# A change to a kernel

A Trainium2 kernel in raw Bass. Each change is traced through the code before it is run; then its result is given, and at the end why.

## The inputs

From the reference program:

~~~python
kernel_name = 'mk_adaln_d1_jaxref_r8_23ed2e'
~~~

The reference program's inputs, by name, type and shape:

~~~text
L0_attn_x: float32 [2, 1024, 256]
L0_attn_Wq: float32 [256, 256]
L0_attn_Wk: float32 [256, 256]
L0_attn_Wv: float32 [256, 256]
L0_attn_Wo: float32 [256, 256]
L0_attn_Wg1: float32 [256, 16]
L0_attn_Wg2: float32 [16, 256]
L0_attn_norm_weight: float32 [256]
L0_ffn_gate_w: float32 [16, 256]
L0_ffn_expert_gate_up: float32 [16, 352, 256]
L0_ffn_expert_down: float32 [16, 256, 176]
L0_ffn_shared_gate_up: float32 [1408, 256]
L0_ffn_shared_down: float32 [256, 704]
L0_ffn_shared_gate_vec: float32 [1, 256]
L0_c: float32 [2, 256]
L0_wmod: float32 [256, 1536]
~~~

## The kernel

This version passes the check below. Parts that the changes do not touch are left out, as marked.

~~~python
from contextlib import ExitStack
import numpy as np
import concourse.bass as bass
from concourse import mybir
F32 = mybir.dt.float32
I32 = mybir.dt.int32
U32 = mybir.dt.uint32
BF16 = mybir.dt.bfloat16
F32R = mybir.dt.float32r
ALU = mybir.AluOpType
ACT = mybir.ActivationFunctionType
AX = mybir.AxisListType
P = 128
B, N, D = 2, 1024, 256
H, HD = 16, 16
KC = D // P
NCH = N // P
NT = B * NCH
# ... lines 19 to 24 left out
E, TOPK = 16, 4
I_E = 176
HC = I_E // 2
SI = 704
SM = -(-SI // P)
NQ = NT * TOPK
NJ = NT * TOPK + E
SHARED_T = 4
SHARED_STEPS = NT // SHARED_T
EARLY = SHARED_STEPS // 2
# ... lines 35 to 40 left out
def build(nc, x, Wq, Wk, Wv, Wo, Wg1, Wg2, norm_w, c, wmod, router_w, expert_gu, expert_d, shared_gu, shared_d,
          rope, decay, decay_q, decay_k, decay_s, state_mask, ident_in, out):
    h2_rows = nc.dram_tensor("h2_rows", [NT * P, D], F32, kind="Internal").ap()
    y_rows = nc.dram_tensor("y_rows", [(NQ + NJ) * P, D], F32, kind="Internal").ap()
    with ExitStack() as ctx, ExitStack() as attention, ExitStack() as routing:
# ... lines 46 to 53 left out
        ident = sb("ident", [P, P])
# ... lines 55 to 59 left out
        h2T = sb("h2T", [P, KC, NT * P])
# ... lines 61 to 64 left out
        score_bank = [ctx.enter_context(nc.psum_tensor(f"score_bank{g}", [P, HG, P], F32)) for g in range(HG)]
        a_bank = [ctx.enter_context(nc.psum_tensor(f"a_bank{b}", [P, 512], F32)) for b in range(B)]
        v_bank = ctx.enter_context(nc.psum_tensor("v_bank", [P, 512], F32))
        g_bank = ctx.enter_context(nc.psum_tensor("g_bank", [P, 512], F32))
# ... lines 69 to 85 left out
        rope_t = at("rope_t", [P, NCH, 2, HD])
# ... lines 87 to 126 left out
        ws_gu = sb("ws_gu", [P, KC, 2, SM * P])
        ws_d = sb("ws_d", [P, SM, D])
# ... lines 129 to 134 left out
        job_expert = sb("job_expert", [1, NJ], I32)
        token_of = sb("token_of", [P, NJ], I32)
        choice_of = sb("choice_of", [P, NJ], I32)
        s_silu = [sb(f"s_silu{i}", [P, 512]) for i in range(2)]
        s_up = [sb(f"s_up{i}", [P, 512]) for i in range(2)]
        s_hid = sb("s_hid", [P, SM, 512])
        acc = sb("acc", [P, EARLY * SHARED_T, D])
# ... lines 142 to 152 left out
        before = rt("before", [P, P], BF16)
# ... lines 154 to 170 left out
        job_ge = rt("job_ge", [1, NJ, E])
        job_sum = rt("job_sum", [1, NJ])
# ... lines 173 to 178 left out
        blk_hot = rt("blk_hot", [P, HOT, TOPK, 2, NJ], BF16)
        zero_b = rt("zero_b", [P, 2 * NJ], BF16)
        empty_row = rt("empty_row", [P, NJ])
        slot_high = rt("slot_high", [P, NJ])
        slot_num = rt("slot_num", [P, NJ])
        slot_empty = rt("slot_empty", [P, NJ])
        slot_tok = rt("slot_tok", [P, NJ])
        slot_tok_i = rt("slot_tok_i", [P, NJ], I32)
        slot_dst = rt("slot_dst", [P, NJ])
# ... lines 188 to 202 left out
        consts_in, w_mod_in, c_in, w_in_in = sem("consts_in"), sem("w_mod_in"), sem("c_in"), sem("w_in_in")
        c_silu_done, c_rows_done = sem("c_silu_done"), sem("c_rows_done")
        mod_cols_ready, mod_cols_done = sem("mod_cols_ready"), sem("mod_cols_done")
        mod_rows_ready, mod_rows_done = sem2("mod_rows_ready"), sem("mod_rows_done")
        gate_steps, mod_copied = sem("gate_steps"), sem("mod_copied")
        gb_steps = sem("gb_steps")
# ... lines 209 to 225 left out
        w_e_in, ws_in, w_r_in = sem("w_e_in"), sem("ws_in"), sem("w_r_in")
# ... lines 227 to 230 left out
        s_gu_ready, s_silu_done, s_hid_done, s_y_ready, s_y_done = (sem("s_gu_ready"), sem("s_silu_done"), sem("s_hid_done"),
# ... lines 232 to 236 left out
        hidT_ready, hidT_done, ye_ready, ye_done = sem("hidT_ready"), sem("hidT_done"), sem("ye_ready"), sem("ye_done")
# ... lines 238 to 252 left out
        def run_steps(eng, step):
            step(0, "a")
            step(1, "ab")
            with eng.Fori(2, NCH) as n:
                step(n, "abc")
            step(NCH, "bc")
            step(NCH + 1, "c")
        bank = [t[:, :, :].rearrange("p a t -> p (a t)") for t in score_bank] + [a_bank[0][:, :], v_bank[:, :], a_bank[1][:, :], g_bank[:, :]]
        w_gu_flat = w_gu[:, :, :, :].rearrange("p e k n -> p (e k n)")
        w_d_flat = w_d[:, :, :, :].rearrange("p e c n -> p (e c n)")
        ROUTE_BANK, COUNT_BANK = bank[4], bank[5]
# ... lines 264 to 267 left out
        late = range(EARLY, SHARED_STEPS)
        combined = [t for q in late for m in range(SHARED_T) for t in (q * SHARED_T + m, (q - EARLY) * SHARED_T + m)]
        finished = [t for q in late for t in [(q - EARLY) * SHARED_T + m for m in range(SHARED_T)] + [q * SHARED_T + m for m in range(SHARED_T)]]
# ... lines 271 to 279 left out
            eng.wait_ge(steps, n + 4)
            eng.tensor_tensor(g, gate_sgn[i][:, :], gate_max[i][:, :], ALU.mult).then_inc(steps, 1)
            eng.wait_ge(steps, n + 5)
        def run_jobs(eng, step):
            for s in range(4):
                step(0, s, "xghy"[0:s + 1])
            for u in range(4):
                step(1, u, "xghy")
            with eng.Fori(2, NJ // 4) as i:
                for u in range(4):
                    step(i, u, "xghy")
            for s in range(3):
                step(NJ // 4, s, "xghy"[s + 1:])
        block = ctx.enter_context(nc.Block())
# ... lines 294 to 300 stand in the diff
            sp.dma_start(rope_t[:, :, :, :], rope.rearrange("(j p) s d -> p j s d", p=P)).then_inc(consts_in, 16)
            sp.dma_start(decay_q_t[:, :, :], decay_q).then_inc(consts_in, 16)
            sp.dma_start(decay_k_t[:, :], decay_k).then_inc(consts_in, 16)
            sp.dma_start(decay_s_t[:, :, :], decay_s).then_inc(consts_in, 16)
            sp.dma_start(state_mask_t[:, :, :], state_mask).then_inc(consts_in, 16)
            sp.dma_start(norm_col[:, :], norm_w).then_inc(consts_in, 16)
            sp.dma_start(decay_t[:, :, :, :], decay).then_inc(consts_in, 16)
            sp.dma_start(w_gu[:, :, :, :], expert_gu.rearrange("e (k p) n -> p e k n", p=P)).then_inc(w_e_in, 16)
            sp.dma_start(w_r[:, :, :], router_w.rearrange("(k p) e -> p k e", p=P)).then_inc(w_r_in, 16)
            def store_h2(n):
                for b in range(B):
                    sp.wait_ge(h2_done[b], n)
                    sp.dma_start(h2_rows[bass.ds((n + (b * NCH - 1)) * P, P), :], h2[b][:, :]).then_inc(h2_stored[b], 16)
            with sp.Fori(1, NCH - 1) as n:
                store_h2(n)
            for b in range(B):
                sp.wait_ge(qkT_ready[b], NCH)
                sp.wait_ge(k_dec_done[b], NCH)
            sp.dma_start(ws_gu[:, :, :, :], shared_gu.rearrange("(k p) s n -> p k s n", p=P)).then_inc(ws_in, 16)
            sp.dma_start(ws_d[:, :, :], shared_d.rearrange("(m p) n -> p m n", p=P)).then_inc(ws_in, 16)
            store_h2(NCH - 1)
            store_h2(NCH)
            for b in range(B):
                sp.wait_ge(h2_stored[b], 16 * NCH)
                sp.wait_ge(h2T_done[b], NCH)
            sp.dma_start(w_d[:, :, :, :], expert_d.rearrange("e (c p) n -> p e c n", p=HC)).then_inc(w_e_in, 16)
            for i, t in enumerate(finished):
                sp.wait_ge(result_done, i + 1)
                sp.dma_start(out[t * P:(t + 1) * P, :], result[i % 2][:, :]).then_inc(stored[i % 2], 16)
            for u in range(2):
                sp.wait_ge(stored[u], 16 * (NT // 2))
        @block.scalar
        def _(act):
            act.dma_start(w_mod, wmod.rearrange("(k p) n -> p k n", p=P)).then_inc(w_mod_in, 16)
            for w, off in ((Wq, 0), (Wk, D), (Wv, 2 * D), (Wg1, 3 * D)):
# ... lines 336 to 342 stand in the diff
                for i in range(2):
                    last = act.copy(mod_rows[b][:, 2 * i:2 * i + 2, :], score_bank[2 * b + i][:, :, :].rearrange("p a t -> p (a t)").rearrange("p (i d) -> p i d", d=D))
                last.then_inc(mod_copied, 1)
            def modulate(b, n, parts):
                act.wait_ge(xT_ready[b], n + 1)
                if "b" not in parts:
                    act.wait_ge(mod_cols_done, 2)
                for k in range(KC):
                    last = act.activation(hT[b][:, k, :], a_bank[b][:, k * P:(k + 1) * P], ACT.Identity,
                                          bias=mod_cols[:, 0, k, b:b + 1], scale=mod_cols[:, 1, k, b:b + 1])
                last.then_inc(hT_done[b], 1)
            def silu_qk(b, n):
                act.wait_ge(qk_ready[b], n + 1)
                act.activation(qk[b][:, :, :], heads(a_bank[b][:, :]), ACT.Silu).then_inc(qk_done[b], 1)
# ... lines 357 to 371 left out
            def square(b, n):
                act.wait_ge(o_g_done[b], n)
                act.activation(o_sq[b][:, :, :], o_g[b][:, :, :], ACT.Square).then_inc(o_sq_done[b], 1)
            def copy_oT(b, n):
                act.wait_ge(oT_ready[b], n)
                if isinstance(n, int) and n == 1:
                    act.wait_ge(mod_cols_done, 3)
                for k in range(KC):
                    last = act.activation(oT[b][:, k, :], oT_bank[b][:, k * P:(k + 1) * P], ACT.Copy, scale=norm_half[:, k:k + 1])
                last.then_inc(oT_done[b], 1)
            def step(n, parts):
                if "a" in parts:
                    modulate(0, n, parts)
                if "c" in parts:
# ... lines 386 to 394 stand in the diff
                    gate_tanh(0, n)
                if "a" in parts:
                    silu_qk(1, n)
                if "b" in parts:
                    copy_o(0, n)
                    gate_tanh(1, n)
                    square(0, n)
                if "a" in parts:
                    copy_vg(0, n)
                if "c" in parts:
                    act.wait_ge(h2T_ready, n - 1)
                    for b in range(B):
                        act.copy(h2T[:, :, bass.ds((n + (b * NCH - 2)) * P, P)],
                                 h2T_bank[:, b * D:(b + 1) * D].rearrange("p (k t) -> p k t", k=KC)).then_inc(h2T_done[b], 1)
                if "b" in parts:
                    copy_o(1, n)
# ... lines 411 to 416 stand in the diff
                if "a" in parts:
                    copy_kT(0, n)
                    copy_qT(1, n)
                    copy_kT(1, n)
            run_steps(act, step)
            for b in range(B):
                act.wait_ge(h2_stored[b], 16 * NCH)
            act.wait_ge(logitsT_ready, 1)
            act.copy(logitsT[:, :, :], bank[7].rearrange("p (q t) -> p q t", t=P)).then_inc(logitsT_done, 1)
            act.wait_ge(gap_done, 1)
            act.activation(weight_e[:, :, :], gap[:, :, :], ACT.Exp)
            act.activation(shared_th[:, :], logits[:, :, E], ACT.Tanh, scale=0.5).then_inc(exp_done, 1)
            def shared_silu(q, m):
                i = q * SM + m
                act.wait_ge(s_gu_ready, i + 1)
                at_least(act, s_hid_done, i - 1)
                last = act.activation(s_silu[m % 2][:, :], bank[2 * (m % 2)], ACT.Silu)
                if q < EARLY:
                    last = act.copy(s_up[m % 2][:, :], bank[2 * (m % 2) + 1])
                last.then_inc(s_silu_done, 1)
            def job_step(i, u, parts):
                s = i * 4 + u
                if "x" in parts:
                    act.wait_ge(xeT_ready, s + 1)
                    at_least(act, gu_ready, s - 1)
                    act.copy(xeT[u % 2][:, :, :], bank[u % 2][:, 0:D].rearrange("p (k t) -> p k t", k=KC)).then_inc(xeT_done, 1)
                if "g" in parts:
                    act.wait_ge(gu_ready, s)
                    at_least(act, hid_done, s - 2)
                    act.activation(sg[(u + 1) % 2][:, :], bank[2 + (u + 1) % 2][:, 0:I_E], ACT.Silu).then_inc(sg_done, 1)
                if "y" in parts:
                    act.wait_ge(ye_ready, s - 2)
                    at_least(act, y_stored[(u + 1) % 4], (i + (u - 3) // 4) * 16)
                    act.copy(ys[(u + 1) % 4][:, :], bank[6 + (u + 1) % 2][:, 0:D]).then_inc(ye_done, 1)
            for q in range(EARLY):
                for m in range(SM):
# ... lines 453 to 455 left out
                for t in range(SHARED_T):
                    n = q * SHARED_T + t
                    act.wait_ge(s_y_ready, n + 1)
                    act.activation(acc[:, n, :], bank[6 + t % 2][:, 0:D], ACT.Copy, scale=shared_gate[:, n:n + 1]).then_inc(s_y_done, 1)
            run_jobs(act, job_step)
            for q in late:
                for m in range(SM):
                    shared_silu(q, m)
        @block.gpsimd
        def _(pool):
            pool.memset(half_neg[:, :], -0.5).then_inc(consts_set, 1)
            pool.memset(settle_from[:, :], 0.0).then_inc(consts_set, 1)
            for b in range(B):
                pool.memset(state[b][:, :, :], 0.0).then_inc(state_done[b], 1)
                pool.memset(rot[b][:, :, :, :], 0.0).then_inc(consts_set, 1)
                pool.memset(k_dec[b][:, :, :], 0.0).then_inc(consts_set, 1)
            pool.wait_ge(consts_set, 6)
            rstd_view = rstd1[:, :].rearrange("p (b j) -> p b j", b=B)
            def rstd(half):
                pool.wait_ge(ln1_steps, (half + 1) * (NT + 1))
                cols = slice(half * NCH // 2, (half + 1) * NCH // 2)
                pool.tensor_tensor(rstd_view[:, :, cols], rstd_view[:, :, cols],
# ... lines 478 to 483 stand in the diff
                settle_pool(4 + b)
                sin = rope_t[:, bass.ds(n, 1), 1, :]
                pool.tensor_tensor(rope_b[b][:, :, 0:half], qk[b][:, :, half:HD],
                                   sin[:, :, 0:half].to_broadcast([P, 2 * H, half]), ALU.mult)
                pool.tensor_tensor(rope_b[b][:, :, half:HD], qk[b][:, :, 0:half],
                                   sin[:, :, half:HD].to_broadcast([P, 2 * H, half]), ALU.mult).then_inc(rope_b_done[b], 1)
            def decay_keys(b, n):
                pool.wait_ge(rot_done[b], n + 1)
                at_least(pool, gate_state_ready[b], n)
                pool.tensor_tensor(k_dec[b][:, :, 0:HD], rot[b][:, 1, :, 0:HD],
                                   decay_k_t[:, :].unsqueeze(2).to_broadcast([P, H, HD]), ALU.mult).then_inc(k_dec_done[b], 1)
            def rms_norm(b, n):
                pool.wait_ge(ss_eps_done[b], n)
                pool.tensor_tensor(rms[b][:, :], ss_eps[b][:, :], half_neg[:, :], ALU.pow).then_inc(rms_done[b], 1)
            def second_norm(b, n):
                pool.wait_ge(var2_done[b], n)
                pool.tensor_tensor(rstd2[b][:, :], var2[b][:, :], half_neg[:, 0:1], ALU.pow).then_inc(rstd2_done[b], 1)
                pool.wait_ge(xn2_done[b], n)
                pool.tensor_tensor(h2_scaled[b][:, :], xn2[b][:, :], mod_rows[b][:, 2, :], ALU.mult).then_inc(h2_scaled_done[b], 1)
                pool.wait_ge(h2_scaled_done[b], n)
                pool.tensor_tensor(h2[b][:, :], h2_scaled[b][:, :], mod_rows[b][:, 1, :], ALU.add).then_inc(h2_done[b], 1)
            def step(n, parts):
                if "b" in parts:
                    for b in range(B):
                        pool.wait_ge(state_done[b], n)
                        pool.tensor_tensor(state_old[b][:, :, :], state[b][:, :, :], decay_s_t[:, :, :],
# ... lines 510 to 520 stand in the diff
                    decay_keys(0, n)
                    rope_sin(1, n)
                if "b" in parts:
                    rms_norm(0, n)
                if "a" in parts:
                    decay_keys(1, n)
                if "b" in parts:
                    rms_norm(1, n)
                if "c" in parts:
                    for b in range(B):
                        pool.wait_ge(h2_stored[b], (n - 1) * 16)
                    pool.wait_ge(h2T_ready, n - 1)
                if "b" in parts:
                    second_norm(0, n)
            run_steps(pool, step)
# ... lines 536 to 541 left out
            pool.iota(empty_row[:, :], [[P, NJ]], base=NQ * P + 1, channel_multiplier=1, allow_small_or_imprecise_dtypes=True).then_inc(iota_done, 1)
# ... lines 543 to 545 left out
            for q in range(EARLY):
                at_least(pool, s_y_ready, q * SHARED_T)
                for m in range(SM):
                    pool.wait_ge(s_silu_done, q * SM + m + 1)
                    pool.tensor_tensor(s_hid[:, m, :], s_silu[m % 2][:, :], s_up[m % 2][:, :], ALU.mult).then_inc(s_hid_done, 1)
# ... lines 551 to 555 left out
            def scatter_job(s, u):
                pool.wait_ge(ye_done, s + 1)
# ... lines 558 to 573 left out
            with pool.Fori(2, NJ // 4) as i:
                for u in range(4):
                    job_step(i, u)
            for s in range(NJ - 7, NJ):
                scatter_job(s, s % 4)
            for u in range(4):
                pool.wait_ge(y_stored[u], 16 * (NJ // 4))
# ... lines 581 to 584 left out
        def _(dve):
# ... lines 586 to 588 left out
                tiles = [b * NCH + half * NCH // 2 + j for b in range(B) for j in range(NCH // 2)]
                for t in tiles:
                    if t % 4 == 0:
                        dve.wait_ge(x_in[t // 4], 16)
                    dve.bn_stats(bn[:, t, :], x_all[:, t, :]).then_inc(ln1_steps, 1)
                dve.wait_ge(ln1_steps, half * (NT + 1) + NT // 2)
                for t in tiles:
                    dve.bn_aggr(mean_var[:, t, :], bn[:, t, :]).then_inc(ln1_steps, 1)
                dve.wait_ge(ln1_steps, half * (NT + 1) + NT)
                cols = slice(half * NCH // 2, (half + 1) * NCH // 2)
                dve.tensor_scalar(rstd1[:, :].rearrange("p (b j) -> p b j", b=B)[:, :, cols],
                                  mean_var[:, :, 1].rearrange("p (b j) -> p b j", b=B)[:, :, cols], LN_EPS, None, ALU.add).then_inc(ln1_steps, 1)
            statistics(0)
            dve.wait_ge(mod_cols_ready, 1)
            dve.tensor_copy(mod_cols[:, 0, :, :], a_bank[0][:, 0:KC * B].rearrange("p (k b) -> p k b", b=B)).then_inc(mod_cols_done, 1)
# ... lines 604 to 610 stand in the diff
                    dve.wait_ge(mod_copied, b + 1)
                    gate(dve, b, 0, 0, gate_steps)
                    dve.tensor_scalar(mod_rows[b][:, 2, :], mod_rows[b][:, 2, :], 1.0, None, ALU.add)
                    dve.tensor_tensor(w_og[b][:, :, :], w_o[:, :, :], mod_rows[b][:, 0, :].unsqueeze(1).to_broadcast([P, KC, D]),
                                      ALU.mult).then_inc(mod_rows_done, 1)
            def tile(b, n):
                return bass.ds(n + (b * NCH - 1), 1)
            def first_norm(n):
                for b in range(B):
                    at_least(dve, xT_ready[b], n)
                    t = bass.ds(n % NCH + b * NCH, 1)
                    dve.tensor_scalar(xn[b][:, :], x_all[:, t, :], mean_var[:, t, 0], rstd1[:, t],
                                      ALU.subtract, ALU.mult).then_inc(xn_done[b], 1)
            def rotate_cos(b, n):
                dve.wait_ge(qk_done[b], n + 1)
# ... lines 626 to 661 left out
            def normalize_output(b, n):
                dve.wait_ge(rms_done[b], n)
                dve.tensor_tensor(o_n[b][:, :, :], o_g[b][:, :, :], rms[b][:, :].unsqueeze(2).to_broadcast([P, H, HD]),
                                  ALU.mult).then_inc(o_n_done[b], 1)
# ... lines 666 to 670 left out
                dve.bn_stats(bn2[b][:, :], x_all[:, tile(b, n), :]).then_inc(ln2_steps[b], 1)
                dve.wait_ge(ln2_steps[b], n * 2 - 1)
                settle_dve(2 + b)
                dve.bn_aggr(mv2[b][:, :], bn2[b][:, :]).then_inc(ln2_steps[b], 1)
                dve.wait_ge(ln2_steps[b], n * 2)
                dve.tensor_scalar(var2[b][:, :], mv2[b][:, 1:2], LN_EPS, None, ALU.add).then_inc(var2_done[b], 1)
            def normalize_x2(b, n):
                dve.wait_ge(rstd2_done[b], n)
                dve.tensor_scalar(xn2[b][:, :], x_all[:, tile(b, n), :], mv2[b][:, 0:1], rstd2[b][:, 0:1],
                                  ALU.subtract, ALU.mult).then_inc(xn2_done[b], 1)
            def step(n, parts):
                if "b" in parts:
                    decay_queries(0, n)
                if "c" in parts:
                    add_residual(1, n - 1)
# ... lines 686 to 692 stand in the diff
                    mask_state(0, n)
                if "a" in parts:
                    rotate_sum(0, n)
                if "b" in parts:
                    decay_queries(1, n)
                if "c" in parts:
                    normalize_x2(1, n - 1)
                if "b" in parts:
                    mask_scores(1, n)
                    gate_output(0, n)
                if "a" in parts:
                    rotate_cos(1, n)
                if "b" in parts:
                    mean_square(0, n)
                if "a" in parts:
                    rotate_sum(1, n)
# ... lines 709 to 720 stand in the diff
                    normalize_x2(0, n)
            dve.wait_ge(rstd1_done, 1)
            first_norm(0)
            statistics(1)
            run_steps(dve, step)
            for b in range(B):
                dve.wait_ge(h2_stored[b], 16 * NCH)
            links = 0
            def link(instruction):
                nonlocal links
                links += 1
                instruction.then_inc(route, 1)
                dve.wait_ge(route, links)
            def per_choice(ap):
# ... lines 735 to 773 left out
            link(dve.tensor_tensor(job_ge[:, :, :], block_end[0:1, :].unsqueeze(1).to_broadcast([1, NJ, E]),
                                   iota_f[0:1, 0:NJ].unsqueeze(2).to_broadcast([1, NJ, E]), ALU.is_le))
# ... lines 776 to 781 left out
            def hot_rows(i, u):
                for k in range(TOPK):
                    q = i * (HOT * TOPK) + (u * TOPK + k)
                    dve.tensor_scalar(row_hot[:, u, k, :], iota_f[:, :], slot_row[:, bass.ds(q, 1)], None, ALU.is_equal)
                    last = dve.scalar_tensor_tensor(blk_hot[:, u, k, :, :], iota_f[:, 0:NJ].unsqueeze(1).to_broadcast([P, 2, NJ]),
                                                    slot_blk[:, bass.ds(q, 1)],
                                                    number[:, bass.ds(q, 1), :].rearrange("p q s -> p (q s)").unsqueeze(2).to_broadcast([P, 2, NJ]),
# ... lines 789 to 797 left out
            link(dve.tensor_scalar(slot_high[:, :], ROUTE_BANK[:, 0:NJ], float(1 << VB), None, ALU.mult))
            link(dve.tensor_tensor(slot_num[:, :], slot_high[:, :], ROUTE_BANK[:, NJ:2 * NJ], ALU.add))
            dve.tensor_scalar(slot_tok[:, :], slot_num[:, :], 1.0, 0.0, ALU.subtract, ALU.max)
            link(dve.scalar_tensor_tensor(slot_empty[:, :], slot_num[:, :], 0.0, empty_row[:, :], ALU.is_equal, ALU.mult))
            dve.scalar_tensor_tensor(slot_dst[:, :], slot_num[:, :], 1.0, slot_empty[:, :], ALU.subtract, ALU.add)
            link(dve.tensor_copy(slot_tok_i[:, :], slot_tok[:, :]))
            dve.tensor_scalar(token_of[:, :], slot_tok_i[:, :], TOPK.bit_length() - 1, None, ALU.logical_shift_right).then_inc(tokens_done, 1)
            dve.tensor_copy(choice_of[:, :], slot_dst[:, :]).then_inc(tokens_done, 1)
            def job_step(i, u, parts):
                s = i * 4 + u
                if "g" in parts:
                    dve.wait_ge(sg_done, s)
                    at_least(dve, hidT_ready, s - 2)
                    dve.tensor_tensor(hid[(u + 1) % 2][:, :], sg[(u + 1) % 2][:, :], bank[2 + (u + 1) % 2][:, I_E:2 * I_E],
                                      ALU.mult).then_inc(hid_done, 1)
                if "h" in parts:
                    dve.wait_ge(hidT_ready, s - 1)
# ... lines 815 to 820 stand in the diff
                links2 += 1
                instruction.then_inc(sums, 1)
                dve.wait_ge(sums, links2)
            def weighted_rows(t, first, target):
                nonlocal used
                y = y4[used % 4]
                dve.wait_ge(y_back[used % 4], 16 * (used // 4 + 1))
                for k in range(TOPK):
                    if k == 0 and first is None:
                        op = dve.tensor_scalar(target, y[:, 0, :], weight[:, t, 0:1], None, ALU.mult)
                    else:
                        op = dve.scalar_tensor_tensor(target, y[:, k, :], weight[:, t, k:k + 1], target if k else first, ALU.mult, ALU.add)
                    add(op)
                used += 1
# ... lines 835 to 841 left out
            for q in late:
                dve.wait_ge(s_y_ready, q * SHARED_T)
                for m in range(SM):
                    dve.wait_ge(s_silu_done, q * SM + m + 1)
                    dve.tensor_tensor(s_hid[:, m, :], s_silu[m % 2][:, :], bank[2 * (m % 2) + 1], ALU.mult).then_inc(s_hid_done, 1)
                    if m < SHARED_T:
                        weighted_rows(q * SHARED_T + m, None, pre[m][:, :])
                        t = (q - EARLY) * SHARED_T + m
                        weighted_rows(t, acc[:, t, :], total[:, :])
                        finish(t)
                for m in range(SHARED_T):
                    t = q * SHARED_T + m
                    dve.wait_ge(s_y_ready, t + 1)
                    links2 += 1
                    dve.scalar_tensor_tensor(total[:, :], bank[6 + m % 2][:, 0:D], shared_gate[:, t:t + 1], pre[m][:, :],
                                             ALU.mult, ALU.add).then_inc(sums, 1)
                    dve.wait_ge(sums, links2)
                    finish(t)
        @block.tensor
        def _(pe):
            pe.wait_ge(w_mod_in, 16)
            pe.wait_ge(c_rows_done, 1)
            for i in range(2):
                for m in range(KC):
                    for k in range(KC):
                        last = pe.matmul(a_bank[0][:, (i * KC + m) * B:(i * KC + m + 1) * B],
# ... lines 868 to 880 stand in the diff
                for g in range(HG):
                    q0 = PAD * g
                    last = pe.matmul(score_bank[g][:, r, :], kT[b][q0:q0 + HD, r, :], qT[b][q0:q0 + HD, r, :],
                                     start=True, stop=True)
                if r == NR - 1:
                    last.then_inc(scores_ready[b], 1)
            def attend(b, r):
                for g in range(HG):
                    pe.matmul(o_bank[b][PAD * g:PAD * g + HD, r, :], state[b][:, r, g * HD:(g + 1) * HD], qdT[b][:, r, :],
                              start=True, stop=False)
                for g in range(HG):
                    h = r * HG + g
                    last = pe.matmul(o_bank[b][PAD * g:PAD * g + HD, r, :], v[b][:, h * HD:(h + 1) * HD], probs[b][:, g, r, :],
                                     start=False, stop=True)
                if r == NR - 1:
                    last.then_inc(o_ready[b], 1)
            def output_rows(b, n):
                pe.wait_ge(o_copied[b], n)
                for r in range(NR):
                    last = pe.transpose(o_rows_bank[b][:, r, :], oP[b][:, r, :], ident[:, :])
# ... lines 901 to 911 left out
            def transpose_x(b, n):
                pe.wait_ge(xn_done[b], n + 1)
                at_least(pe, qkT_done[b], n)
                for k in range(KC):
                    last = pe.transpose(a_bank[b][:, k * P:(k + 1) * P], xn[b][:, k * P:(k + 1) * P], ident[:, :])
# ... lines 917 to 929 left out
            def transpose_q(b):
                for r in range(NR):
                    pe.transpose(a_bank[b][:, r * P:(r + 1) * P], rot[b][:, 0, HG * r:HG * (r + 1), :].rearrange("p h d -> p (h d)"), ident[:, :])
            def transpose_k(b):
                for r in range(NR):
                    last = pe.transpose(kT_bank[b][:, r * P:(r + 1) * P], rot[b][:, 1, HG * r:HG * (r + 1), :].rearrange("p h d -> p (h d)"), ident[:, :])
                last.then_inc(qkT_ready[b], 1)
            def transpose_o(b, n):
                pe.wait_ge(o_n_done[b], n)
                for k in range(KC):
                    last = pe.transpose(oT_bank[b][:, k * P:(k + 1) * P],
                                        o_n[b][:, :, :].rearrange("p h d -> p (h d)")[:, k * P:(k + 1) * P], ident[:, :])
                last.then_inc(oT_ready[b], 1)
            def project_y(b, n):
                pe.wait_ge(oT_done[b], n)
                if isinstance(n, int) and n == 1 and b == 0:
                    pe.wait_ge(mod_rows_done, B)
                for k in range(KC):
                    last = pe.matmul(y_bank[b], oT[b][:, k, :], w_og[b][:, k, :], start=(k == 0), stop=(k == KC - 1))
                last.then_inc(y_ready[b], 1)
            def step(n, parts):
# ... lines 951 to 958 stand in the diff
                    scores(0, 0)
                if "c" in parts:
                    pe.wait_ge(state_new_done[1], n - 1)
                    transpose_o(1, n - 1)
                if "a" in parts:
                    transpose_x(1, n)
# ... lines 965 to 972 stand in the diff
                    project_qk(0, 0)
                if "b" in parts:
# ... lines 975 to 980 stand in the diff
                    project_qk(0, 1)
                if "b" in parts:
                    gate_state(0, n)
                if "a" in parts:
                    pe.wait_ge(hT_done[1], n + 1)
                    project_qk(1, 0)
                if "b" in parts:
                    pe.wait_ge(qkT_done[1], n)
                    pe.wait_ge(qd_done[0], n)
                    pe.wait_ge(state_done[0], n)
                    pe.wait_ge(probs_done[0], n)
                    scores(1, 0)
                    attend(0, 0)
                    scores(1, 1)
# ... lines 995 to 1009 left out
                    project_g1(0)
                if "b" in parts:
                    pe.wait_ge(probs_done[1], n)
                if "c" in parts:
                    for b in range(B):
                        pe.wait_ge(h2_done[b], n - 1)
                        for k in range(KC):
                            last = pe.transpose(h2T_bank[:, b * D + k * P:b * D + (k + 1) * P], h2[b][:, k * P:(k + 1) * P], ident[:, :])
                    last.then_inc(h2T_ready, 1)
                if "b" in parts:
                    pe.wait_ge(state_done[1], n)
                    pe.wait_ge(qd_done[1], n)
                    for r in range(NR):
                        attend(1, r)
                if "a" in parts:
# ... lines 1025 to 1036 stand in the diff
                if "a" in parts:
                    pe.wait_ge(rot_done[1], n + 1)
                    transpose_q(1)
                if "b" in parts:
                    project_y(0, n)
                if "a" in parts:
                    pe.wait_ge(vg_done[1], n + 1)
                    transpose_k(1)
                if "c" in parts:
                    for b in range(B):
                        pe.wait_ge(h2T_done[b], n - 1)
            run_steps(pe, step)
            for b in range(B):
                pe.wait_ge(h2T_done[b], NCH)
            pe.wait_ge(w_r_in, 16)
            for t in range(NT):
                q0 = RW * (t % HG)
                for k in range(KC):
                    last = pe.matmul(bank[7][q0:q0 + RW, t // HG * P:(t // HG + 1) * P], w_r[:, k, :], h2T[:, k, t * P:(t + 1) * P],
                                     start=(k == 0), stop=(k == KC - 1))
            last.then_inc(logitsT_ready, 1)
            pe.wait_ge(logitsT_done, 1)
            for i in range(NT // HG):
                last = pe.transpose(ROUTE_BANK[:, i * P:(i + 1) * P], logitsT[:, i, :], ident[:, :])
            last.then_inc(logits_ready, 1)
            def count_tokens():
                pe.wait_ge(masks_done, 1)
                pe.matmul(COUNT_BANK[:, 0:NT * E], before[:, :], mask[:, :, :].rearrange("p t e -> p (t e)"), start=True, stop=False)
                for d in range(1, NT):
                    pe.matmul(COUNT_BANK[:, d * E:NT * E], ones[:, :], mask[:, 0:NT - d, :].rearrange("p t e -> p (t e)"),
                              start=False, stop=(d == NT - 1))
                pe.matmul(COUNT_BANK[:, NT * E:NT * E + E], ones[:, :], mask_sum[:, :], start=True, stop=True).then_inc(counts_ready, 1)
                pe.matmul(ROUTE_BANK[:, 0:2 * NJ], zero_b[:, 0:P], zero_b[:, :], start=True, stop=False)
            def place_tokens(t):
                pe.wait_ge(hot_done, t + 1)
                for k in range(TOPK):
# ... lines 1073 to 1090 stand in the diff
                                     start=(m == 0), stop=(m == SM - 1))
                last.then_inc(s_y_ready, 1)
            def expert_of(job):
                return pe.value_load(job_expert[0:1, bass.ds(job, 1)], min_val=0, max_val=E - 1)
            def job_step(i, u, parts):
                s = i * 4 + u
                if parts == "hy":
                    pe.wait_ge(xeT_done, NJ)
                    shared_hidden(EARLY, 0)
                if "x" in parts:
                    pe.wait_ge(gathered[u], i * 16 + 16)
                    at_least(pe, xeT_done, s - 1)
                    for k in range(KC):
                        last = pe.transpose(bank[u % 2][:, k * P:(k + 1) * P], xg[u][:, k * P:(k + 1) * P], ident[:, :])
                    last.then_inc(xeT_ready, 1)
                if "g" in parts:
# ... lines 1107 to 1109 left out
                    for k in range(KC):
                        last = pe.matmul(bank[2 + (u + 1) % 2][:, 0:2 * I_E], xeT[(u + 1) % 2][:, k, :],
                                         w_gu_flat[:, bass.ds(e * (KC * 2 * I_E) + k * 2 * I_E, 2 * I_E)], start=(k == 0), stop=(k == KC - 1))
                    last.then_inc(gu_ready, 1)
                if "h" in parts:
                    pe.wait_ge(hid_done, s - 1)
                    at_least(pe, hidT_done, s - 3)
                    for h in range(2):
                        last = pe.transpose(bank[4 + u % 2][0:HC, h * P:(h + 1) * P], hid[u % 2][:, h * HC:(h + 1) * HC], ident[:, :])
                    last.then_inc(hidT_ready, 1)
                if "y" in parts:
                    e = expert_of(s - 3)
                    pe.wait_ge(hidT_done, s - 2)
                    at_least(pe, ye_done, s - 4)
                    for h in range(2):
# ... lines 1125 to 1134 stand in the diff
                    if q == EARLY - 1:
                        for t in range(m * NT // SM, (m + 1) * NT // SM):
                            place_tokens(t)
                if q + 1 < EARLY:
                    shared_hidden(q + 1, 0)
                else:
                    pe.matmul(ROUTE_BANK[:, 0:2 * NJ], zero_b[:, 0:P], zero_b[:, :], start=False, stop=True).then_inc(tokens_ready, 1)
                for t in range(SHARED_T):
                    shared_down(q, t)
            pe.wait_ge(s_y_done, EARLY * SHARED_T)
# ... lines 1145 to 1151 stand in the diff
                if q + 1 < SHARED_STEPS:
                    shared_hidden(q + 1, 0)
                else:
                    pe.wait_ge(s_hid_done, NT // SHARED_T * SM)
                for t in range(SHARED_T):
                    shared_down(q, t)
def constants():
    f = np.float32
    slope = (2.0 ** (-8.0 * (np.arange(H, dtype=f) + 1.0) / H)).astype(f)
    log_lam = -slope
    theta = (f(10000.0) ** (-2.0 * np.arange(HD // 2, dtype=f) / HD)).astype(f)
    ang = np.arange(N, dtype=f)[:, None] * theta[None, :]
    cos, sin = np.cos(ang).astype(f), np.sin(ang).astype(f)
    rope = np.stack([np.concatenate([cos, cos], 1), np.concatenate([-sin, sin], 1)], 1)
    i = np.arange(P, dtype=f)
# ... lines 1167 to 1176 left out
    return {
        "rope": rope.astype(f), "decay": np.ascontiguousarray(decay), "decay_q": dqT, "decay_k": dk,
        "decay_s": (mask * lam_c).reshape(P, NR, HG * HD), "state_mask": mask.reshape(P, NR, HG * HD), "ident": np.eye(P, dtype=f),
    }
def kernel(**inputs):
# ... lines 1182 to 1184 left out
    pad = SM * P - SI
# ... lines 1186 to 1208 left out
~~~

## The check

Each version is built for the chip and then run in the instruction-level simulator with its race detector on. The run must end, and the outputs must be finite and agree with the reference within bounds. A version can fail by a data race, a semaphore race, a deadlock, NaN or inf, wrong values, a read of memory that it has not written, or a refusal by the build. The simulator fills memory that was never written with NaN and refuses most reads of bytes that still belong to an earlier tile.

## Change 1, to the kernel above

~~~diff
--- before.py
+++ after.py
@@ -294,7 +294,7 @@
         @block.sync
         def _(sp):
             sp.dma_start(c_raw[:, :, :], c).then_inc(c_in, 16)
-            sp.dma_start(ident[:, :], ident_in).then_inc(consts_in, 16)
+            sp.dma_start(ident[:, :], ident_in).then_inc(c_in, 16)
             x_rows = x.rearrange("(t p) d -> p t d", p=P)
             for j in (0, 8, 4, 12):
                 sp.dma_start(x_all[:, j:j + 4, :], x_rows[:, j:j + 4, :]).then_inc(x_in[j // 4], 16)
@@ -336,7 +336,7 @@
                 act.dma_start(w_in[:, :, off:off + w.shape[1]], w.rearrange("(k p) n -> p k n", p=P)).then_inc(w_in_in, 16)
             act.dma_start(w_g2[:, :], Wg2).then_inc(w_in_in, 16)
             act.dma_start(w_o[:, :, :], Wo.rearrange("(k p) n -> p k n", p=P)).then_inc(w_in_in, 16)
-            act.wait_ge(c_in, 16)
+            act.wait_ge(c_in, 32)
             act.activation(c_silu[:, :, :], c_raw[:, :, :], ACT.Silu).then_inc(c_silu_done, 1)
             def copy_mod(b):
                 act.wait_ge(mod_rows_ready[b], 1)
@@ -386,9 +386,6 @@
                     copy_oT(1, n - 1)
                 if "a" in parts:
                     modulate(1, n, parts)
-                if parts == "a":
-                    for b in range(B):
-                        copy_mod(b)
                 if "a" in parts:
                     silu_qk(0, n)
                 if "b" in parts:
@@ -411,6 +408,10 @@
                     square(1, n)
                 if "a" in parts:
                     copy_vg(1, n)
+                if parts == "a":
+                    for b in range(B):
+                        copy_mod(b)
+                if "a" in parts:
                     copy_qT(0, n)
                 if "b" in parts:
                     copy_oT(0, n)
@@ -478,6 +479,7 @@
                                    half_neg[:, 0:NCH].rearrange("p (b j) -> p b j", b=B), ALU.pow).then_inc(rstd1_done, 1)
             rstd(0)
             rstd(1)
+            pool.wait_ge(consts_in, 16 * 7)
             def rope_sin(b, n):
                 half = HD // 2
                 pool.wait_ge(qk_done[b], n + 1)
@@ -510,11 +512,11 @@
                                            ALU.mult).then_inc(state_old_done[b], 1)
                 if "a" in parts:
                     rope_sin(0, n)
-                if parts == "a":
+                if parts == "ab":
+                    pool.wait_ge(mod_rows_done, B)
+                if parts == "bc":
                     for b in range(B):
-                        pool.wait_ge(mod_copied, b + 1)
                         gate(pool, b, 3, 1, gb_steps)
-                    pool.wait_ge(mod_rows_done, B)
                 if "c" in parts:
                     second_norm(1, n - 1)
                 if "a" in parts:
@@ -604,7 +606,6 @@
             dve.tensor_scalar(mod_cols[:, 1, :, :], a_bank[0][:, KC * B:2 * KC * B].rearrange("p (k b) -> p k b", b=B),
                               1.0, None, ALU.add).then_inc(mod_cols_done, 1)
             def scale_wo():
-                dve.wait_ge(consts_in, 16 * 8)
                 dve.tensor_scalar(norm_half[:, :], norm_col[:, :], 0.5, None, ALU.mult).then_inc(mod_cols_done, 1)
                 dve.wait_ge(w_in_in, 16 * 6)
                 for b in range(B):
@@ -686,7 +687,7 @@
                 if "b" in parts:
                     mask_scores(0, n)
                 if parts == "a":
-                    scale_wo()
+                    dve.wait_ge(consts_in, 16 * 7)
                 if "a" in parts:
                     rotate_cos(0, n)
                 if "b" in parts:
@@ -709,12 +710,14 @@
                     if parts == "ab":
                         dve.wait_ge(rstd1_done, 2)
                     first_norm(n + 1)
+                if parts == "a":
+                    scale_wo()
                 if "b" in parts:
                     update_state(0, n)
                     mask_state(1, n)
                     update_state(1, n)
+                    normalize_output(0, n)
                     gate_output(1, n)
-                    normalize_output(0, n)
                     mean_square(1, n)
                     add_residual(0, n)
                     normalize_output(1, n)
@@ -815,6 +818,7 @@
                     at_least(dve, ye_ready, s - 3)
                     dve.tensor_copy(hidT[u % 2][:, :, :], bank[4 + u % 2][0:HC, 0:2 * P].rearrange("p (c t) -> p c t", c=2)).then_inc(hidT_done, 1)
             run_jobs(dve, job_step)
+            dve.wait_ge(gb_steps, 5 * B)
             links2, used, done = 0, 0, 0
             def add(instruction):
                 nonlocal links2
@@ -868,13 +872,21 @@
                                          w_mod[:, k, i * D + m * P:i * D + (m + 1) * P], c_silu[:, k, :],
                                          start=(k == 0), stop=(k == KC - 1))
             last.then_inc(mod_cols_ready, 1)
+            def shared_hidden(q, m):
+                i = q * SM + m
+                if i >= 2:
+                    pe.wait_ge(s_hid_done, i - 1)
+                for g in range(2):
+                    for k in range(KC):
+                        last = pe.matmul(bank[2 * (m % 2) + g], ws_gu[:, k, g, m * P:(m + 1) * P], h2T[:, k, q * 512:(q + 1) * 512],
+                                         start=(k == 0), stop=(k == KC - 1))
+                last.then_inc(s_gu_ready, 1)
             def modulate_rows(b):
                 for i in range(2):
                     for k in range(KC):
                         last = pe.matmul(score_bank[2 * b + i][:, :, :].rearrange("p a t -> p (a t)"), c_rows[:, k, b, :],
                                          w_mod[:, k, 2 * D + i * 512:2 * D + (i + 1) * 512], start=(k == 0), stop=(k == KC - 1))
                 last.then_inc(mod_rows_ready[b], 1)
-            pe.wait_ge(consts_in, 16 * 8)
             pe.wait_ge(mod_cols_done, 2)
             EW = HG * HD
             def scores(b, r):
@@ -951,8 +963,6 @@
                 if "a" in parts:
                     transpose_x(0, n)
                 if "b" in parts:
-                    if "c" not in parts:
-                        pe.wait_ge(mod_copied, B)
                     pe.wait_ge(qkT_done[0], n)
                     at_least(pe, o_g_done[1], n - 1)
                     at_least(pe, x2_done[0], n - 1)
@@ -965,8 +975,6 @@
                 if "b" in parts:
                     scores(0, 1)
                 if parts == "a":
-                    for b in range(B):
-                        modulate_rows(b)
                     pe.wait_ge(w_in_in, 16 * 6)
                 if "a" in parts:
                     pe.wait_ge(hT_done[0], n + 1)
@@ -975,6 +983,9 @@
                     scores(0, 2)
                 if "c" in parts:
                     project_y(1, n - 1)
+                if parts == "c":
+                    pe.wait_ge(ws_in, 16 * 2)
+                    shared_hidden(0, 0)
                 if "b" in parts:
                     scores(0, 3)
                 if "a" in parts:
@@ -1025,12 +1036,17 @@
                     pe.wait_ge(vg_done[0], n + 1)
                     project_v(1)
                     project_g1(1)
+                if parts == "a":
+                    for b in range(B):
+                        modulate_rows(b)
                 if "b" in parts:
                     output_rows(1, n)
                 if "a" in parts:
                     pe.wait_ge(rot_done[0], n + 1)
                     at_least(pe, o_g_done[0], n)
                     transpose_q(0)
+                    if parts == "a":
+                        pe.wait_ge(mod_copied, B)
                     transpose_k(0)
                 if "b" in parts:
                     transpose_o(0, n)
@@ -1073,18 +1089,11 @@
                     last = pe.matmul(ROUTE_BANK[:, 0:2 * NJ], row_hot[:, t % HOT, k, :], blk_hot[:, t % HOT, k, :, :].rearrange("p s j -> p (s j)"),
                                      start=False, stop=False)
                 last.then_inc(hot_used, 1)
-            def shared_hidden(q, m):
-                i = q * SM + m
-                if i >= 2:
-                    pe.wait_ge(s_hid_done, i - 1)
-                for g in range(2):
-                    for k in range(KC):
-                        last = pe.matmul(bank[2 * (m % 2) + g], ws_gu[:, k, g, m * P:(m + 1) * P], h2T[:, k, q * 512:(q + 1) * 512],
-                                         start=(k == 0), stop=(k == KC - 1))
-                last.then_inc(s_gu_ready, 1)
             def shared_down(q, t):
                 if t == 0:
                     pe.wait_ge(s_hid_done, (q + 1) * SM)
+                    if q >= EARLY:
+                        pe.wait_ge(ye_done, NJ)
                 at_least(pe, s_y_done if q < EARLY else result_done, q * SHARED_T + t - 1 if q < EARLY else (q - EARLY) * 2 * SHARED_T + SHARED_T + t - 1)
                 for m in range(SM):
                     last = pe.matmul(bank[6 + t % 2][:, 0:D], s_hid[:, m, t * P:(t + 1) * P], ws_d[:, m, :],
@@ -1125,10 +1134,9 @@
                         last = pe.matmul(bank[6 + (u + 1) % 2][:, 0:D], hidT[(u + 1) % 2][:, h, :],
                                          w_d_flat[:, bass.ds(e * (2 * D) + h * D, D)], start=(h == 0), stop=(h == 1))
                     last.then_inc(ye_ready, 1)
-            pe.wait_ge(ws_in, 16 * 2)
             for q in range(EARLY):
                 for m in range(SM):
-                    if q == 0 or m > 0:
+                    if m > 0:
                         shared_hidden(q, m)
                     if q == 0 and m == SM // 2:
                         count_tokens()
@@ -1145,7 +1153,6 @@
             pe.wait_ge(tokens_done, 2)
             pe.wait_ge(w_e_in, 32)
             run_jobs(pe, job_step)
-            pe.wait_ge(ye_done, NJ)
             for q in late:
                 for m in range(1, SM):
                     shared_hidden(q, m)
~~~

### Trace

1. The diff in order.
- The `ident` DMA moves from `consts_in` to `c_in`.
- ACT waits `c_in` 32 instead of 16.
- ACT's `copy_mod` moves to after `copy_vg(1, n)` in step "a".
- Pool gains a wait for `consts_in` 112.
- Pool's `gate(pool, b, 3, 1, gb_steps)` moves from "a" to "bc", and its wait on `mod_rows_done` moves to "ab".
- DVE's `scale_wo` loses the 128 wait, which becomes 112 before `rotate_cos(0, n)`. `scale_wo` itself moves after `first_norm(n + 1)`.
- `normalize_output(0, n)` precedes `gate_output(1, n)`.
- DVE waits `gb_steps` for 5*B after the jobs.
- PE loses its `consts_in` wait.
- `modulate_rows` moves behind `project_g1(1)`, and the `mod_copied` wait moves before `transpose_k(0)`.
- `shared_hidden(0, 0)` and the `ws_in` wait move to step "c".
- The wait for `ye_done` NJ moves into the late `shared_down`.

2. Can a wait now miss its count? `consts_in` keeps rope, decay_q, decay_k, decay_s, state_mask, norm_col and decay: seven DMAs, 112. `c_in` receives two, 32. Both waits ask for the full total, since by the Trainium skill's DMA page two DMAs in flight on one semaphore can fill a smaller count. The counts agree.

3. Does PE read `ident` before it lands? PE's first transpose follows `mod_cols_done` 2. DVE gives that after `mod_cols_ready`, and PE gives that after waiting `c_rows_done`. The lines filling `c_rows` are left out, but its source is `c_silu`, which ACT writes after `c_in` 32. The chain carries the ident DMA.

4. Who reads the other constants? Pool reads `rope_t`, `decay_k_t` and `decay_s_t`, all after its new wait. DVE's first use in step "a" is in `rotate_cos(0, 0)`, after 112. `norm_col` is read in `scale_wo`, later on the same queue. ACT reads `norm_half` after `mod_cols_done` 3. The readers are covered.

5. Can step "a" deadlock?
- PE issues `transpose_x`, both `project_qk`, waits `vg_done[0]`, projects v and g for b=1, then issues `modulate_rows(0)` and `(1)`.
- ACT performs `copy_vg(1, 0)` before `copy_mod`. Its source matmuls precede `modulate_rows` on PE, so no cycle forms.
- PE then waits `rot_done[0]` 1. DVE gives it in `rotate_sum(0, 0)`, before `scale_wo`.
- PE waits `mod_copied` 2, which ACT gives before `copy_qT(0, 0)`.
- `scale_wo` waits `mod_copied` 1 and 2, and `w_in_in` 96.
- Pool waits `mod_rows_done` 2 only in "ab". Every party can advance.

6. Do the row matmuls meet live data in `score_bank[0..3]`? The only work of step "a" before them is x transposes into `a_bank` and projections. `transpose_q(0)` writes `a_bank[0]`. `transpose_k(0)` may use a score bank (the definition of `kT_bank` is left out), and it sits behind `mod_copied` 2. The same wait precedes `scores(0, 0)` of step "ab" on PE, so removing the later wait leaves nothing open.

7. Is `w_mod` still intact at its later read? It is a view whose definition is left out. The printed lines show no overwrite in step "a", so this cannot be settled further.

8. Pool's gate in "bc" runs at n = 8. Its input row 3 comes from `copy_mod`. Pool waited `mod_rows_done` 2, and DVE waited `mod_copied` before giving that. The visible gate body increments `steps` and waits `n + 5`. Two gates give 10, equal to `5 * B`. DVE's wait comes before the final sums. The h2 computation reads rows 1 and 2, and row 0 belongs to DVE. Could the temporaries overlap `ws_gu`, which SP loads after `k_dec_done` 8? Their placement is left out, so no fault is shown.

9. Does the swapped `normalize_output(0, n)` wait for something behind it? It needs `rms_done[0]` n. Pool reaches `rms_norm(0, n)` after `second_norm(1, n-1)`, `decay_keys(0, n)` and `rope_sin(1, n)`. Their DVE inputs are `add_residual(1, n-1)`, `normalize_x2(1, n-1)` and `rotate_sum(0, n)`, all earlier on DVE. `ss_eps` for b=0 comes from `mean_square(0, n)`, also earlier. ACT's `square(0, n)` does not need `o_g_done[1]`. For `o_n[0]`, the read by PE's `transpose_o(0, n-1)` precedes all PE work of step n that DVE has already waited for in the scores and state chain. No cycle, and the reuse is ordered.

10. `shared_hidden(0, 0)` at n = 9 writes banks 0 and 1. It reads `h2T[:, :, 0:512]`, tiles 0 to 3 of batch 0, copied by n = 4 and awaited by PE in step tails. `ws_in` 32: SP needs h2 only up to 6, plus `qkT_ready` 8 and `k_dec_done` 8, before those loads. None needs PE's step "c". The function is now defined before `run_steps`.

11. Is an earlier result in banks 0 or 1 still unread? The waits `o_g_done[1]` and `x2_done[0]` before `scores(0, 0)` are inside the "b" branch and do not run at n = 9. However, `project_y(1, 8)` waits `oT_done[1]` 8, which follows `o_n_done[1]` 8. DVE gives that after `gate_output(1, 8)` and `add_residual(0, 8)`. Both readers are therefore behind PE. `y_bank[1]` is written between `scores(0, 2)` and `scores(0, 3)` in a full step, so it cannot sit in a live score bank.

12. Does the last h2 transpose overwrite the shared result? `h2T_bank` is written after `shared_hidden(0, 0)` and before ACT's `shared_silu(0, 0)`. Its alias is left out. A bank among 2, 3 or 4 to 7 is harmless, while 0 or 1 would lose the result. No printed line puts it there. Logits use bank 7, `ROUTE_BANK` bank 4 and `COUNT_BANK` bank 5. The loop's `if m > 0` skips exactly the moved call, and `s_gu_ready` keeps its order.

13. Does moving `ye_done` expose banks 2 and 3? `shared_hidden(EARLY, 1)` writes both. In tail step s = NJ+1 PE waited `hid_done` NJ, and the DVE multiply behind it had waited `sg_done`, so both readers are finished. Banks 0 and 1 are guarded by `xeT_done` NJ, and banks 6 and 7 are first written in `shared_down`, behind `ye_done` NJ. ACT completes the job copies before the late silu work, so that wait can be met.

14. Forecast. Semaphore totals, the step "a" order and the late bank reuse all close. The riskiest new access is `shared_hidden(0, 0)` into banks 0 and 1. Its earlier readers are closed by `pe.wait_ge(oT_done[b], n)` in `project_y`, with the `h2T_bank` alias as the residual doubt. A pass is the likelier result.

Verdict before the run: it passes the check (chance of passing: 77 in 100).

### Result

The version passed the check.

## Why change 1 passed

A near version failed with a data race:

~~~text
RaceCondition: Single-core race (core 0)
READ(rope_t) without proper synchronization with prior op WRITE(rope_t) that updates consts_in to 16, but this READ only waited on consts_in >= 0. The prior op is SDMA packets on HWDGE queue of SP (qSPDynamicHW) engines 0,1,2,3,4,5,6,7,8,9,10,11,12,13,14,15 (#6 on engine 0).
Prior Instruction I-58 :  SP DMACopy out=[dt.float32@rope_t_set:[[256, 128], [32, 8], [1, 32]]] in=[dt.float32@in_rope_set:[[32, 128], [4096, 8], [1, 32]]] queue=qSPDynamicHW mode=Copy oob_is_err=True cce_op=AluOpType.bypass single_packet=False ant_dge_precooked=True  update:S[consts_in]+=16
[cut]
~~~

From that version to this one:

~~~diff
--- before.py
+++ after.py
@@ -480,4 +480,5 @@
             rstd(0)
             rstd(1)
+            pool.wait_ge(consts_in, 16 * 7)
             def rope_sin(b, n):
                 half = HD // 2
@@ -606,5 +607,4 @@
                               1.0, None, ALU.add).then_inc(mod_cols_done, 1)
             def scale_wo():
-                dve.wait_ge(consts_in, 16 * 7)
                 dve.tensor_scalar(norm_half[:, :], norm_col[:, :], 0.5, None, ALU.mult).then_inc(mod_cols_done, 1)
                 dve.wait_ge(w_in_in, 16 * 6)
@@ -687,4 +687,6 @@
                 if "b" in parts:
                     mask_scores(0, n)
+                if parts == "a":
+                    dve.wait_ge(consts_in, 16 * 7)
                 if "a" in parts:
                     rotate_cos(0, n)
@@ -715,6 +717,6 @@
                     mask_state(1, n)
                     update_state(1, n)
+                    normalize_output(0, n)
                     gate_output(1, n)
-                    normalize_output(0, n)
                     mean_square(1, n)
                     add_residual(0, n)
~~~

The easiest place to break was the first read of `rope_t`. The old kernel had `pe.wait_ge(consts_in, 16 * 8)` ahead of all projections. `rope_sin` waits for `qk_done`, which ACT gives after `qk_ready` from PE, so Pool inherited that wait. DVE had its own inside `scale_wo()`, which stood before `rotate_cos(0, n)`.

The change removes the PE wait and moves `scale_wo()` behind `first_norm(n + 1)`. Two lines take over: `pool.wait_ge(consts_in, 16 * 7)` before the steps, and `dve.wait_ge(consts_in, 16 * 7)` just before `rotate_cos(0, n)`. Seven DMAs of 16 remain on the semaphore, so 112 is the full total.

The near version had neither line there; its DVE wait stood inside the later `scale_wo()`. Its message reports a `rope_t` read that "only waited on consts_in >= 0" against the SP write I-58. The reader is not named: likely Pool's `rope_sin`, or DVE's `rotate_cos`. The rule comes from the message, and the Trainium skill's DMA page agrees: only the completion semaphore's full increment shows that the data landed.

The `normalize_output` swap does not bear on `rope_t`. The simulator's pass settles nothing about the chip.

The trace in hindsight. The forecast was right. Step 4 decided it, with the total of 112 from step 2; it did not spell out that Pool had formerly been covered through PE.

Step 10 is false where it says tiles 0 to 3 were "copied by n = 4". ACT's index is `(n + (b * NCH - 2)) * P`, so tile 3 of batch 0 is copied at n = 5. The conclusion stands, since n = 5 is still before n = 9.

Steps 3, 6, 7, 8 and 12 rested partly on left-out lines: the `c_rows` fill, the `kT_bank` alias, the `w_mod` view, the gate temporaries and the `h2T_bank` alias. The pass settles those doubts for the checker.

To carry over. When a change removes a wait on input DMAs or moves it later, list the engines that relied on it directly or through other semaphores, and find for each a wait for the full count before its first read.
